# A change to a kernel

A Trainium2 kernel in raw Bass. Each change is traced through the code before it is run; then its result is given, and at the end why.

## The inputs

From the reference program:

~~~python
kernel_name = 'mk_adaln_d1_jaxref_r8_e18a4b'
~~~

The reference program's inputs, by name, type and shape:

~~~text
L0_attn_x: float32 [2, 1024, 256]
L0_attn_Wq: float32 [256, 256]
L0_attn_Wk: float32 [256, 256]
L0_attn_Wv: float32 [256, 256]
L0_attn_Wg1: float32 [256, 16]
L0_attn_Wg2: float32 [16, 256]
L0_attn_bg2: float32 [256]
L0_attn_Wgate: float32 [256, 256]
L0_attn_norm_w: float32 [16]
L0_attn_Wo: float32 [256, 256]
L0_ffn_gate_w: float32 [8, 256]
L0_ffn_expert_fc1: float32 [8, 176, 256]
L0_ffn_expert_fc2: float32 [8, 176, 256]
L0_ffn_expert_proj: float32 [8, 256, 176]
L0_ffn_shared_fc1: float32 [704, 256]
L0_ffn_shared_fc2: float32 [704, 256]
L0_ffn_shared_proj: float32 [256, 704]
L0_ffn_shared_gate_w: float32 [1, 256]
L0_c: float32 [2, 256]
L0_wmod: float32 [256, 1536]
~~~

## The kernel

This version passes the check below. Parts that the changes do not touch are left out, as marked.

~~~python
from contextlib import ExitStack
import concourse.bass as bass
from concourse import mybir
F32 = mybir.dt.float32
U32 = mybir.dt.uint32
I32 = mybir.dt.int32
ALU = mybir.AluOpType
ACT = mybir.ActivationFunctionType
AX_X = mybir.AxisListType.X
P = 128
BATCH, SEQ, HID = 2, 1024, 256
HEADS, HEAD = 16, 16
CHUNK = 64
# ... lines 14 to 16 left out
NE, TOPK, FE, FS = 8, 2, 176, 704
TOK = BATCH * SEQ
KC = HID // P
NTILE = TOK // P
BLK = 512
NBLK = TOK // BLK
BPB = SEQ // BLK
TPB = BLK // P
CPB = BLK // CHUNK
NPAIR = P // 32
FEH = FE // 2
FTS = (FS + P - 1) // P
ETILES = 40
EGRP = 8
XPAIRS = EGRP // 2
XS_ROWS = ETILES * P
HX = HID + 5
NOWHERE = 1 << 20
X_TOK, X_W0, X_TURN, X_DW, X_EXP = range(HID, HX)
# ... lines 36 to 90 stand in the diff
EARLY_UP = 3
SHARED_PARTS += [("U", NBLK - 1, f) for f in range(EARLY_UP)]
FILL_PLACES = [(4, "gates", 1), (4, "half", 1), (4, "second", 1), (4, "norm", 4), (4, "stats", 2), (4, "ln", 3),
               (4, "transposed", 2), (4, "top2", 1), (4, "scatter", len(SHARED_PARTS))]
FILL = {}
for slot_, place_, n_ in FILL_PLACES:
# ... lines 97 to 103 stand in the diff
              router, e_up, e_down, s_up, s_down, out):
    with ExitStack() as ctx:
        def sb(name, shape, dt=F32):
            return ctx.enter_context(nc.sbuf_tensor(name, shape, dt))
        def ps(name, shape):
            return ctx.enter_context(nc.psum_tensor(name, shape, F32))
        def sem(name):
            return ctx.enter_context(nc.semaphore(name))
        xs_dram = nc.dram_tensor("xs_sorted", (XS_ROWS, HX), F32, kind="Internal").ap()
        ys_dram = nc.dram_tensor("ys_tokens", (TOPK * TOK, HID), F32, kind="Internal").ap()
        work = [ps("work0", [P, 512]), ps("work1", [P, 512])]
        at_ps = [ps(f"at_ps{j}", [P, 512]) for j in range(NPAIR)]
        o_ps = [ps("o_even", [P, 512]), ps("o_odd", [P, 512])]
        x_sb = sb("x_sb", [P, NTILE, HID])
# ... lines 118 to 121 left out
        hT = sb("hT", [P, KC, BLK])
        tT = sb("tT", [P, BLK])
        lr_bias = sb("lr_bias", [P, 1])
        za = sb("za", [P, KC, BLK])
        h2T_of = [h2T[:, 0, :, :], h2T[:, 1, :, :], za[:, :, :], hT[:, :, :]]
        ktok = xn2[:, :, :].rearrange("p t (g c) -> p t g c", g=KC)
        gk = sb("gk", [P, KC, BLK])
# ... lines 129 to 133 left out
        def part(n):
            taken[0] += n
            assert taken[0] <= 12288
            return arena[:, taken[0] - n:taken[0]]
# ... lines 138 to 140 left out
        vpad = part(TPB * KC * NPAIR * 64).rearrange("p (t r w) -> p t r w", t=TPB, r=KC * NPAIR)
# ... lines 142 to 165 left out
        tmp = sb("tmp", [P, 2, HID])
        rows = sb("rows", [P, BATCH, 4, HID])
        GA, SB_, CB1, GB = range(4)
# ... lines 169 to 179 left out
        wq_sb, wk_sb, wv_sb, wgate_sb, wo_sb = (sb(n, [P, KC, HID]) for n in
                                                ("wq_sb", "wk_sb", "wv_sb", "wgate_sb", "wo_sb"))
        wg1_sb = sb("wg1_sb", [P, KC, 32])
        wg2_sb = sb("wg2_sb", [P, HID])
# ... lines 184 to 226 left out
        second = sb("second", [P, XPAIRS, 2])
        turned = sb("turned", [P, XPAIRS, 2, 2])
        goal = sb("goal", [P, XPAIRS, 2, 2])
        goal_u = sb("goal_u", [P, ETILES], U32)
        yout = er_pos[:, :, :].rearrange("p a (t c) -> p a t c", t=2)
        ld_x = [sem(f"ld_x{i}") for i in range(NBLK)]
        ld_c, ld_mod, ld_wg, ld_wgate, ld_wv, ld_wk, ld_wq, ld_wo, ld_rout, ld_sh, ld_ex = (
# ... lines 234 to 240 stand in the diff
            sem(n) for n in ("csil_ready", "csilb_ready", "modc_ready", "modr_ready", "rows_ready"))
        ln_var, ln_rstd = [sem("ln1_var"), sem("ln2_var")], [sem("ln1_rstd"), sem("ln2_rstd")]
        xn_ready, ht_ready, tt_ready = sem("xn_ready"), sem("ht_ready"), sem("tt_ready")
        zabs_done, zmin_done, zln_done = sem("zabs_done"), sem("zmin_done"), sem("zln_done")
        r_ready, gbase_ready = sem("r_ready"), sem("gbase_ready")
        neg_ready, pos_ready, fac_ready = sem("neg_ready"), sem("pos_ready"), sem("fac_ready")
        sg_ready, v_ready, kh_ready, qeo_ready, qf_ready = (
            sem(n) for n in ("sg_ready", "v_ready", "kh_ready", "qeo_ready", "qf_ready"))
        ktok_ready, kvin_ready, state_ready, decay_ready, tst_ready = (
            sem(n) for n in ("ktok_ready", "kvin_ready", "state_ready", "decay_ready", "tst_ready"))
        at_full, atm_ready, set_used = (sem(n) for n in ("at_full", "atm_ready", "set_used"))
        ms_full = sem("ms_full")
        sq_ready, mln_done, rms_ready, m_ready, y_ready = (
            sem(n) for n in ("sq_ready", "mln_done", "rms_ready", "m_ready", "y_ready"))
        woev_done, x1_ready, h2tok_ready, h2T_ready = (
            sem(n) for n in ("woev_done", "x1_ready", "h2tok_ready", "h2T_ready"))
        logit_ready, sge_ready, sgate_ready = sem("logit_ready"), sem("sge_ready"), sem("sgate_ready")
        silu_done, hs_ready, shev_done = sem("silu_done"), sem("hs_ready"), sem("shev_done")
        picked_ready, rank_full, rank_read, dlog_ready, pexp_ready, posu_ready, texp_ready = (
            sem(n) for n in ("picked_ready", "rank_full", "rank_read", "dlog_ready", "pexp_ready", "posu_ready",
                             "texp_ready"))
        xs_ready, ld_xt, xt_full, xT_ready, up_full, esilu_done, h_ready = (
            sem("xs_ready"), [sem(f"ld_xt{i}") for i in range(XPAIRS)], sem("xt_full"), sem("xT_ready"),
            sem("up_full"), sem("esilu_done"), sem("h_ready"))
        hTp_full, hTe_ready, down_full, y_out, ys_stored = (
            sem("hTp_full"), sem("hTe_ready"), sem("down_full"), sem("y_out"), [sem(f"ys_st{i}") for i in range(4)])
        goal_ready, texp1_ready, tok_ready = sem("goal_ready"), sem("texp1_ready"), sem("tok_ready")
        ld_y = [sem(f"ld_y{i}") for i in range(NBLK)]
        comb_done, out_stored = sem("comb_done"), [sem(f"out_stored{i}") for i in range(TPB)]
        def released(key):
            kind, blk, j = key
            return {
# ... lines 273 to 285 stand in the diff
                "SB": [(hs_ready, FTS * blk + j + 1)],
# ... lines 287 to 293 stand in the diff
            def __init__(self, eng, s):
                self.eng, self.s, self.n = eng, s, 0
            def did(self, ins):
                self.n += 1
                ins.then_inc(self.s, 1)
                return self.n
            def sync(self):
                self.eng.wait_ge(self.s, self.n)
        block = ctx.enter_context(nc.Block())
        @block.sync
        def _(sp):
            sp.dma_start(x_sb[:, 0:TPB, :], x[0:BLK, :].rearrange("(t p) c -> p t c", p=P)).then_inc(ld_x[0], 16)
# ... lines 306 to 310 left out
            sp.wait_ge(zero_ready, 3)
            sp.dma_start(wg1_sb[:, :, 0:LOWR], wg1.rearrange("(k p) n -> p k n", p=P)).then_inc(ld_wg, 16)
            for j in range(NPAIR):
                sp.dma_start(wg2_sb[32 * j:32 * j + LOWR, :], wg2).then_inc(ld_wg, 16)
# ... lines 315 to 328 left out
            for k in range(KC):
                up_rows = s_up[k * P:(k + 1) * P, :].rearrange("p (a f) -> p a f", a=2)
                sp.dma_start(sup_sb[:, k, :, :], up_rows[:, :, 0:(FTS - 1) * P]).then_inc(ld_sh, 16)
                sp.dma_start(sup_tail[:, k, :].rearrange("p (a f) -> p a f", a=2),
                             up_rows[:, :, (FTS - 1) * P:FS]).then_inc(ld_sh, 16)
            sp.dma_start(sdn_sb[:, 0:FTS - 1, :],
                         s_down[0:(FTS - 1) * P, :].rearrange("(f p) n -> p f n", p=P)).then_inc(ld_sh, 16)
            sp.dma_start(sdn_sb[0:FS - (FTS - 1) * P, FTS - 1, :], s_down[(FTS - 1) * P:FS, :]).then_inc(ld_sh, 16)
            sp.wait_ge(zero_ready, 5)
# ... lines 338 to 363 left out
            for t in range(NTILE):
                sp.wait_ge(comb_done, t + 1)
                sp.dma_start(out[t * P:(t + 1) * P, :], x_sb[:, t, :]).then_inc(out_stored[t % TPB], 16)
# ... lines 367 to 369 left out
        def _(pool):
            g = nc.gpsimd
            steps = Steps(pool, pool_step)
            g.memset(wg1_sb[:, :, :], 0.0).then_inc(zero_ready, 1)
            g.memset(wg2_sb[:, :], 0.0).then_inc(zero_ready, 1)
            steps.did(g.memset(lr_bias[:, :], 0.0))
            g.memset(eps_c[:, :], EPS).then_inc(zero_ready, 1)
            steps.did(g.memset(ident[:, :], 0.0))
            steps.sync()
            g.affine_select(out=ident[:, :], in_=ident[:, :], compare_op=ALU.not_equal, fill=1.0,
                            base=0, pattern=[[-1, P]], channel_multiplier=1).then_inc(ident_ready, 1)
# ... lines 381 to 393 left out
            for e in range(2):
                half = causal[CHUNK * e:CHUNK * (e + 1), :, :]
# ... lines 396 to 415 left out
            g.tensor_scalar(qsel[:, :], pmask[:, :].rearrange("p (h v) -> p h v", v=HEAD)[:, :, 0], SCALE, None,
                            ALU.mult).then_inc(const_pool, 1)
            g.memset(vpad, 0.0).then_inc(zero_ready, 1)
            g.memset(atm, 0.0).then_inc(zero_ready, 1)
# ... lines 420 to 423 left out
            for s in range(NBLK + 1):
                if s >= 1:
                    b = s - 1
                    for e in range(2):
# ... lines 428 to 431 left out
                        g.tensor_tensor(m, m, tokens_of_chunks(sg[:, b % 2, :, :], e), ALU.mult).then_inc(m_ready, 1)
                if s < NBLK:
                    for gr in range(KC):
                        pool.wait_ge(qeo_ready, 4 * s + 2 * gr + 2)
                        g.tensor_tensor(qf[:, gr, :].rearrange("p (c l) -> p c l", c=CPB), qeo[:, gr, :, 0, :],
                                        qeo[:, gr, :, 1, :], ALU.add).then_inc(qf_ready, 1)
# ... lines 438 to 442 left out
                    for gr in range(KC):
                        g.tensor_copy(decay[:, gr, :, 1:CPB],
                                      f_all[:, gr, 1:CPB].unsqueeze(1).broadcast_to([P, 32, CPB - 1])).then_inc(decay_ready, 1)
# ... lines 446 to 469 left out
            def goals(q):
# ... lines 471 to 481 left out
                g.tensor_tensor(goal[:, slot, :, :], turned[:, slot, :, :], xt[:, slot, :, X_TOK:X_W0 + 1],
                                ALU.add).then_inc(goal_ready, 2)
# ... lines 484 to 499 left out
        def silu_up(act, a, blk, f):
            m = SH_F[f][1]
            if blk >= 1 and f == 0:
                wait_unit(act, ("SD", blk - 1, 1))
            wait_unit(act, ("SA", blk, f))
            a.activation(hs[0:m, f, :], bank(("SA", blk, f))[0:m, :], ACT.Silu).then_inc(silu_done, 1)
        @block.scalar
        def _(act):
# ... lines 508 to 516 left out
            act.wait_ge(zero_ready, 3)
            def rstd_of(which, n, at):
                act.wait_ge(ln_var[which], n)
                steps.did(a.activation(lnv[:, which, :], mv[:, which, :, 1], ACT.Ln, bias=eps_c[:, 0:1]))
                steps.sync()
                a.activation(rstd[:, which, :], lnv[:, which, :], ACT.Exp, scale=-0.5).then_inc(ln_rstd[which], 1)
            rstd_of(0, 1, 0)
# ... lines 524 to 530 stand in the diff
                        silu_up(act, a, blk, f)
            def evac_h2T(b):
                for k in range(KC):
                    wait_unit(act, ("HT", b, k))
                    a.activation(h2T_of[b][:, k, :], bank(("HT", b, k))[:, :], ACT.Copy).then_inc(h2T_ready, 1)
# ... lines 536 to 539 left out
            def evac_v(s, jj):
                wait_unit(act, ("V", s, jj))
                for t in range(2):
                    ins = a.activation(free_dims(vpad[:, 2 * jj + t, 0, 0:1], [[64, KC * NPAIR], [48, 2], [1, HEAD]]),
                                       bank(("V", s, jj))[:, t * HID:(t + 1) * HID]
                                       .rearrange("p (r h v) -> p r h v", h=2, v=HEAD), ACT.Copy)
                ins.then_inc(v_ready, 1)
            def evac_xT(s):
                row = s // BPB
                for k in range(KC):
                    wait_unit(act, ("XT", s, k))
                    a.activation(hT[:, k, :], bank(("XT", s, k))[:, :], ACT.Identity,
                                 bias=cols[:, 0, k, row:row + 1], scale=cols[:, 1, k, row:row + 1]).then_inc(ht_ready, 1)
            def x_rows(s):
                act.wait_ge(nmr_ready, s)
                for t in range(TPB):
                    ins = a.activation(xn[:, t, :], x_sb[:, s * TPB + t, :], ACT.Identity,
                                       bias=nmr[:, 0, t:t + 1], scale=rstd[:, 0, t:t + 1])
                ins.then_inc(xn_ready, 1)
            def evac_low_rank(s):
                wait_unit(act, ("LR", s, 0))
                if s == 0:
                    act.wait_ge(const_pool, 1)
                a.activation(tT[:, :], bank(("LR", s, 0))[:, :], ACT.Identity,
# ... lines 564 to 571 stand in the diff
                steps.sync()
                a.activation(za[:, :, :], za[:, :, :], ACT.Ln, bias=1.0).then_inc(zln_done, 1)
            def gate_exps(s):
                for gr in range(KC):
                    act.wait_ge(r_ready, 2 * s + gr + 1)
                    if s >= 1 and gr == 0:
                        act.wait_ge(qeo_ready, 4 * s)
                    a.activation(er_neg[:, gr, :], gk[:, gr, :], ACT.Exp, scale=-1.0 / GATE_NORM).then_inc(neg_ready, 1)
                for gr in range(KC):
                    a.activation(er_pos[:, gr, :], gk[:, gr, :], ACT.Exp, scale=1.0 / GATE_NORM).then_inc(pos_ready, 1)
# ... lines 582 to 587 left out
            def out_squares(b):
                act.wait_ge(set_used, 2 * b + 2)
                for e in range(2):
                    if b >= 1:
                        act.wait_ge(y_ready, 2 * b)
                    a.activation(sq[:, e, :], o_ps[e][:, :], ACT.Square).then_inc(sq_ready, 1)
            def out_rms(b):
                for e in range(2):
                    act.wait_ge(ms_full, 2 * b + e + 1)
                    a.activation(sq[:, e, :], at_ps[e][:, :], ACT.Ln, bias=eps_c[:, 0:1]).then_inc(mln_done, 1)
                for e in range(2):
                    act.wait_ge(mln_done, 2 * b + e + 1)
# ... lines 600 to 606 left out
            for s in range(NBLK + 1):
# ... lines 608 to 613 left out
                if s < NBLK:
                    if s >= 2:
                        act.wait_ge(m_ready, 2 * (s - 1))
                    for gr in range(KC):
                        wait_unit(act, ("G", s, gr))
                        a.activation(sg[:, s % 2, gr, :], bank(("G", s, gr))[:, :], ACT.Silu).then_inc(sg_ready, 1)
# ... lines 620 to 623 left out
                if s < NBLK:
                    if b >= 0:
                        act.wait_ge(set_used, 2 * b + 1)
                    else:
                        act.wait_ge(zero_ready, 4)
# ... lines 629 to 651 left out
                if s < NBLK:
                    evac_v(s, 1)
                    for gr in range(KC):
                        wait_unit(act, ("KT", s, gr))
                        a.activation(ktok[:, :, gr, :], bank(("KT", s, gr))[:, :].rearrange("p (t c) -> p t c", t=TPB),
                                     ACT.Copy).then_inc(ktok_ready, 1)
# ... lines 658 to 677 left out
            a.activation(dtop[:, :, :], dtop[:, :, :], ACT.Copy).then_inc(pexp_ready, 1)
# ... lines 679 to 681 left out
            def evac_rows(i, u):
                act.wait_ge(xt_full, i + 1)
                a.activation(xT[:, u % 2, :], at_ps[u % 2][:, 0:KC * P], ACT.Copy).then_inc(xT_ready, 1)
            def expert_silu(i, u):
                act.wait_ge(up_full, i + 1)
                a.activation(esil[:, u % 2, :], at_ps[2 + u % 2][:, 0:FE], ACT.Silu).then_inc(esilu_done, 1)
# ... lines 688 to 723 left out
        def routing_b(dve, v, steps):
# ... lines 725 to 752 left out
            v.tensor_tensor(posf[:, :, :], at_ps[2][:, 0:P].rearrange("p (t e) -> p t e", t=NTILE),
                            base[:, :, :].rearrange("p e t -> p t e"), ALU.add).then_inc(rank_read, 1)
# ... lines 755 to 762 left out
        def _(dve):
# ... lines 764 to 788 left out
            v.tensor_copy(csil_b[:, :, :, :], csil[:, :, :].unsqueeze(3).broadcast_to([P, KC, BATCH, P])).then_inc(csilb_ready, 1)
            ln_rows(0, 1, xn, 0, xn_ready)
            steps.sync()
            wait_unit(dve, ("MODC", 0, 0))
            modc = bank(("MODC", 0, 0))[:, 0:4 * BATCH].rearrange("p (w k b) -> p w k b", w=2, k=KC)
            v.tensor_copy(cols[:, 0, :, :], modc[:, 0, :, :]).then_inc(modc_ready, 1)
            v.tensor_scalar(cols[:, 1, :, :], modc[:, 1, :, :], 1.0, None, ALU.add).then_inc(modc_ready, 1)
            def finish_mod_rows(b):
                dve.wait_ge(modr_ready, 2 * b + 2)
# ... lines 798 to 816 left out
            def mult_up(blk, f):
                m = SH_F[f][1]
                dve.wait_ge(silu_done, FTS * blk + f + 1)
                if f < FTS - 1:
                    wait_unit(dve, ("SB", blk, f))
# ... lines 822 to 824 left out
                v.tensor_tensor(hs[0:m, f, :], linear, hs[0:m, f, :], ALU.mult).then_inc(hs_ready, 1)
            def add_down(blk, jj, into=None):
                wait_unit(dve, ("SD", blk, jj))
# ... lines 828 to 837 left out
                dve.wait_ge(shev_done, 2 * blk + jj + 1)
                steps.sync()
                xv = x_sb[:, blk * TPB + 2 * jj:blk * TPB + 2 * jj + 2, :]
                if into is None:
                    steps.did(v.tensor_tensor(xv, xv, tmp[:, :, :], ALU.add))
                else:
                    v.tensor_tensor(into, xv, tmp[:, :, :], ALU.add).then_inc(comb_done, 2)
            def fill(s, place):
                for kind, blk, i in FILL.get((s, place), ()):
                    (mult_up if kind == "U" else add_down)(blk, i)
            def evac_logits(b):
                tl = slice(b * TPB, (b + 1) * TPB)
                wait_unit(dve, ("RT", b, 0))
                v.tensor_copy(logits[:, tl, :], bank(("RT", b, 0))[:, 0:TPB * NROUT].rearrange("p (t e) -> p t e", t=TPB)
                              ).then_inc(logit_ready, 1)
# ... lines 853 to 859 left out
            def sgate_of(b):
                tl = slice(b * TPB, (b + 1) * TPB)
                dve.wait_ge(sge_ready, b + 1)
                steps.did(v.tensor_scalar(sgate[:, tl], sgate_e[:, tl], 1.0, None, ALU.add))
                steps.sync()
                steps.did(v.reciprocal(sgate[:, tl], sgate[:, tl]))
                steps.sync()
            def z_min(s):
                if s >= 1:
# ... lines 869 to 877 stand in the diff
                steps.did(v.tensor_tensor(gk[:, gr, :], gk[:, gr, :], za[:, gr, :], ALU.subtract))
                steps.sync()
                starts = gk[:, gr, :].rearrange("p (c l) -> p c l", c=CPB)[:, :, 0]
                v.tensor_copy(gbase[:, gr, :], starts).then_inc(gbase_ready, 1)
# ... lines 882 to 884 left out
                v.tensor_tensor_scan(gk[:, gr, :], resets[:, :], gk[:, gr, :], 0.0,
                                     ALU.mult, ALU.add).then_inc(r_ready, 1)
            def mask_scores(n):
                if n >= 2:
                    dve.wait_ge(set_used, n - 1)
                for j in range(NPAIR):
                    dve.wait_ge(at_full, NPAIR * n + j + 1)
                    v.copy_predicated(atm[:, n % 2, j, :], causal[:, :, :].bitcast(U32).rearrange("p r l -> p (r l)"),
                                      at_ps[j][:, :]).then_inc(atm_ready, 1)
            def h2_rows(b):
                ln_rows(1, b + 1, xn2, b * TPB, None)
                steps.sync()
                ht = h2tok[:, b * TPB:(b + 1) * TPB, 0:HID]
                bc = [rows[:, b // BPB, w, :].unsqueeze(1).broadcast_to([P, TPB, HID]) for w in (CB1, SB_)]
                steps.did(v.tensor_tensor(xn2[:, :, :], xn2[:, :, :], bc[0], ALU.mult))
                steps.sync()
                v.tensor_tensor(ht, xn2[:, :, :], bc[1], ALU.add).then_inc(h2tok_ready, 1)
            def gated_out(b):
                for e in range(2):
                    dve.wait_ge(m_ready, 2 * b + e + 1)
                    ov = o_ps[e][:, :].rearrange("p (g t l) -> p g t l", g=KC, t=TPB)
# ... lines 906 to 921 stand in the diff
                if s >= 1:
# ... lines 923 to 931 stand in the diff
                if s % BPB:
                    steps.did(v.tensor_tensor(carry[:, :, :], state[:, 1 - s % 2, :, :, CPB - 1],
                                              f_all[:, :, 0:1].broadcast_to([P, KC, 32]), ALU.mult))
                    steps.sync()
                    steps.did(v.tensor_tensor(kv_in[:, :, :, 0], kv_in[:, :, :, 0], carry[:, :, :], ALU.add))
                    steps.sync()
                if s >= 1:
                    dve.wait_ge(tst_ready, s)
                v.tensor_tensor_scan(state[:, s % 2, :, :, :].rearrange("p g v c -> p (g v c)"),
                                     decay[:, :, :, :].rearrange("p g v c -> p (g v c)"),
                                     kv_in[:, :, :, :].rearrange("p g v c -> p (g v c)"), 0.0,
                                     ALU.mult, ALU.add).then_inc(state_ready, 1)
            dve.wait_ge(const_pool, 1)
            z_min(0)
            for s in range(NBLK + 1):
# ... lines 947 to 949 left out
                if b >= 0:
                    if s == 1:
                        dve.wait_ge(xs_zero, 16 * (ETILES // 4))
                        dve.wait_ge(zero_ready, 5)
# ... lines 954 to 971 left out
                if s < NBLK:
                    for gr in range(KC):
                        wait_unit(dve, ("K", s, gr))
                        dve.wait_ge(neg_ready, 2 * s + gr + 1)
                        v.tensor_tensor(kh[:, gr, :], bank(("K", s, gr))[:, :], er_neg[:, gr, :], ALU.mult).then_inc(kh_ready, 1)
# ... lines 977 to 982 left out
                if s + 1 < NBLK:
                    dve.wait_ge(ln_rstd[0], s + 2)
                    v.scalar_tensor_tensor(out=nmr[:, 0, :], in0=mv[:, 0, :, 0], scalar=-1.0, in1=rstd[:, 0, :],
                                           op0=ALU.mult, op1=ALU.mult).then_inc(nmr_ready, 1)
                if s < NBLK:
                    for gr in range(KC):
                        wait_unit(dve, ("Q", s, gr))
                        dve.wait_ge(pos_ready, 2 * s + gr + 1)
                        for h_ in range(2):
                            v.scalar_tensor_tensor(
                                out=qeo[:, gr, :, h_, :], in0=bank(("Q", s, gr))[:, :].rearrange("p (c l) -> p c l", c=CPB),
                                scalar=qsel[:, h_:h_ + 1], in1=er_pos[:, gr, :].rearrange("p (c l) -> p c l", c=CPB),
# ... lines 995 to 1008 stand in the diff
            fill(NBLK, "ln")
            fill(NBLK, "transposed")
            evac_logits(NBLK - 1)
            top_two(NBLK - 1)
# ... lines 1013 to 1017 left out
            def expert_h(i, u):
                dve.wait_ge(esilu_done, i + 1)
                v.tensor_tensor(esil[:, u % 2, :], at_ps[2 + u % 2][:, FE:2 * FE], esil[:, u % 2, :],
                                ALU.mult).then_inc(h_ready, 1)
            def evac_hT(i, u):
                dve.wait_ge(hTp_full, i + 1)
                v.tensor_copy(hTe[0:FEH, u % 2, :], o_ps[u % 2][0:FEH, 0:2 * P]).then_inc(hTe_ready, 1)
            def evac_y(i, u):
                dve.wait_ge(down_full, i + 1)
                dve.wait_ge(goal_ready, i + 2 - u % 2)
                v.tensor_scalar(yout[:, (u // 2) % 2, u % 2, :], work[u % 2][:, 0:HID],
                                goal[:, (u // 2) % XPAIRS, u % 2, 1:2], None, ALU.mult).then_inc(y_out, 1)
# ... lines 1030 to 1051 left out
            def combine(n):
# ... lines 1053 to 1061 left out
                xv = x_sb[:, t:t + 2, :]
                if t >= NTILE - TPB:
                    steps.did(v.tensor_tensor(xv, y0, xv, ALU.add))
                else:
                    v.tensor_tensor(xv, y0, xv, ALU.add).then_inc(comb_done, 2)
# ... lines 1067 to 1077 left out
        def shared_up(pe, t_, begin, blk, f):
# ... lines 1079 to 1081 left out
            if f == FTS - 1:
# ... lines 1083 to 1086 left out
                ins.then_inc(unit_full, 1)
                return
            for kind, w in (("SA", 0), ("SB", 1)):
# ... lines 1090 to 1093 left out
                ins.then_inc(unit_full, 1)
        def shared_down(pe, t_, begin, blk, jj):
            pe.wait_ge(hs_ready, FTS * (blk + 1))
            o = begin(("SD", blk, jj))
            for t in range(2):
                tk = slice((2 * jj + t) * P, (2 * jj + t + 1) * P)
                for f, (_, m) in enumerate(SH_F):
                    ins = t_.matmul(o[:, t * HID:(t + 1) * HID], hs[0:m, f, tk], sdn_sb[0:m, f, :],
                                    start=(f == 0), stop=(f == FTS - 1))
            ins.then_inc(unit_full, 1)
        @block.tensor
# ... lines 1105 to 1120 stand in the diff
            o = begin(("MODC", 0, 0))
            for w in range(2):
                for h in range(KC):
                    for k in range(KC):
                        c0 = w * HID + h * P
                        ins = t_.matmul(o[:, (w * KC + h) * BATCH:(w * KC + h + 1) * BATCH], wmod_sb[:, k, c0:c0 + P],
                                        csil[:, k, :], start=(k == 0), stop=(k == KC - 1))
            ins.then_inc(unit_full, 1)
# ... lines 1129 to 1137 stand in the diff
                ins.then_inc(modr_full, 1)
            pe.wait_ge(ident_ready, 1)
            def score(n, q, j):
                tl, gr = q // KC, q % KC
                r = slice(32 * j, 32 * j + 32)
                for e in range(2):
                    c = 4 * (n % 2) + 2 * tl + e
                    ins = t_.matmul(at_ps[j][CHUNK * e:CHUNK * (e + 1), q * P:(q + 1) * P],
                                    kh[r, gr, c * CHUNK:(c + 1) * CHUNK],
# ... lines 1147 to 1158 stand in the diff
            def scores_second(b):
                for j in range(NPAIR):
                    pe.wait_ge(atm_ready, NPAIR * 2 * b + j + 1)
                    for q in range(2 * KC):
                        score(2 * b + 1, q, j)
            def o_reg(gr, t):
                return slice((gr * TPB + t) * CHUNK, (gr * TPB + t + 1) * CHUNK)
# ... lines 1166 to 1178 left out
            def from_chunk(b, n):
                pe.wait_ge(atm_ready, NPAIR * (n + 1))
                for tl in range(2):
                    t = 2 * (n % 2) + tl
                    for gr in range(KC):
                        for h in range(2):
                            q = (tl * KC + gr) * P + h * CHUNK
                            for e in range(2):
                                ks = slice(CHUNK * e, CHUNK * (e + 1))
# ... lines 1188 to 1193 left out
            def fill(s, place):
                for kind, blk, i in FILL.get((s, place), ()):
                    (shared_up if kind == "U" else shared_down)(pe, t_, begin, blk, i)
            def transpose_h2(b):
                pe.wait_ge(h2tok_ready, b + 1)
                for k in range(KC):
# ... lines 1200 to 1202 left out
                    ins.then_inc(unit_full, 1)
            def router(b):
# ... lines 1205 to 1210 left out
                ins.then_inc(unit_full, 1)
            def values(s, jj):
# ... lines 1213 to 1218 left out
                ins.then_inc(unit_full, 1)
            def transpose_x(s):
                pe.wait_ge(xn_ready, s + 1)
                for k in range(KC):
                    o = begin(("XT", s, k))
                    for t in range(TPB):
                        ins = t_.transpose(o[:, t * P:(t + 1) * P], xn[:, t, k * P:(k + 1) * P], ident[:, :])
                    ins.then_inc(unit_full, 1)
            def low_rank(s):
                pe.wait_ge(ht_ready, 2 * s + 2)
                o = begin(("LR", s, 0))
                for gr in range(KC):
                    for k in range(KC):
                        r = slice(32 * (2 * gr + k), 32 * (2 * gr + k) + 32)
                        ins = t_.matmul(o[r, :], wg1_sb[:, k, :], hT[:, k, :], start=True, stop=True)
# ... lines 1234 to 1248 stand in the diff
                    t_.matmul(at_ps[e][:, :], bd16[:, :], sq[:, e, :], start=True, stop=True).then_inc(ms_full, 1)
            def key_rows(s):
                for gr in range(KC):
                    o = begin(("KT", s, gr))
                    pe.wait_ge(kh_ready, 2 * s + gr + 1)
                    for t in range(TPB):
                        ins = t_.transpose(o[:, t * P:(t + 1) * P], kh[:, gr, t * P:(t + 1) * P], ident[:, :])
                    ins.then_inc(unit_full, 1)
            def project_out(b, jj):
                if b == 0:
                    pe.wait_ge(rows_ready, 1)
                pe.wait_ge(y_ready, 2 * b + 2)
                o = begin(("WO", b, jj))
                for t in range(2):
                    tk = slice((2 * jj + t) * P, (2 * jj + t + 1) * P)
                    for k in range(KC):
# ... lines 1265 to 1285 stand in the diff
            low_rank(0)
            mod_rows(0, 1)
            gate_logits(0)
# ... lines 1289 to 1314 stand in the diff
                if s < NBLK:
                    if s == 0:
                        pe.wait_ge(ld_wv, 16)
# ... lines 1318 to 1323 stand in the diff
                fill(s, "half")
                if b >= 0:
# ... lines 1326 to 1335 stand in the diff
                if s < NBLK:
                    if s == 0:
                        pe.wait_ge(ld_wq, 16)
                    for gr in range(KC):
                        project(("Q", s, gr), wq_sb, gr, hT)
                    values(s, 1)
                    key_rows(s)
                if s + 1 < NBLK:
                    transpose_x(s + 1)
                if b >= 0:
# ... lines 1346 to 1361 stand in the diff
            fill(NBLK, "transposed")
            router(NBLK - 1)
            fill(NBLK, "top2")
            pe.wait_ge(picked_ready, 1)
            pv = picked[:, :, :].rearrange("p t e -> p (t e)")
            t_.matmul(at_ps[2][:, 0:P], tri[:, :], pv, start=True, stop=True)
            t_.matmul(at_ps[2][:, P:2 * P], ones[:, :], pv, start=True, stop=True).then_inc(rank_full, 1)
# ... lines 1369 to 1430 left out
            pe.wait_ge(mln_done, 2 * NBLK)
# ... lines 1432 to 1474 left out
~~~

## The check

Each version is built for the chip and then run in the instruction-level simulator with its race detector on. The run must end, and the outputs must be finite and agree with the reference within bounds. A version can fail by a data race, a semaphore race, a deadlock, NaN or inf, wrong values, a read of memory that it has not written, or a refusal by the build. The simulator fills memory that was never written with NaN and refuses most reads of bytes that still belong to an earlier tile.

## Change 1, to the kernel above

~~~diff
--- before.py
+++ after.py
@@ -36,55 +36,64 @@
 NROUT = NE + 1
 SCALE = HEAD ** -0.5
 SH_F = [(f * P, min(P, FS - f * P)) for f in range(FTS)]
+BANKS = {("G", 0): 0, ("G", 1): 1, ("V", 0): 0, ("HT", 0): 1, ("HT", 1): 0, ("K", 0): 1, ("RT", 0): 0, ("K", 1): 2,
+         ("Q", 0): 3, ("Q", 1): 1, ("V", 1): 0, ("KT", 0): 2, ("KT", 1): 3, ("XT", 0): 1, ("XT", 1): 0, ("WO", 0): 2,
+         ("LR", 0): 3, ("WO", 1): 1, ("Z", 0): 2, ("Z", 1): 3}
 def unit_order():
-    units = [("MODC", 0, 0)]
-    def both(kind, blk):
-        units.extend([(kind, blk, 0), (kind, blk, 1)])
+    units = [(("MODC", 0, 0), 0)]
+    def put(kind, blk, j):
+        units.append(((kind, blk, j), BANKS[kind, j]))
+    def turn(*keys):
+        for key in keys:
+            units.append((key, 1 - units[-1][1] % 2))
+    def part(kind, blk, i):
+        turn(*([("SD", blk, i)] if kind == "D" else [("SA", blk, i)] + [("SB", blk, i)][:i < FTS - 1]))
     def fill(s, place):
-        for part, blk, i in FILL.get((s, place), ()):
-            units.extend([("SD", blk, i)] if part == "D" else [("SA", blk, i)] + [("SB", blk, i)][:i < FTS - 1])
-    both("XT", 0)
-    units.append(("LR", 0, 0))
-    for s in range(NBLK + 1):
+        for kind, blk, i in FILL.get((s, place), ()):
+            part(kind, blk, i)
+    for kind, j in (("XT", 0), ("XT", 1), ("LR", 0), ("Z", 0), ("Z", 1)):
+        put(kind, 0, j)
+    for s in range(NBLK):
         b, h = s - 1, s - 2
-        if s < NBLK:
-            both("G", s)
-        fill(s, "gates")
-        if s < NBLK:
-            units.append(("V", s, 0))
+        put("G", s, 0)
+        put("G", s, 1)
+        put("V", s, 0)
         if h >= 0:
-            both("HT", h)
+            put("HT", h, 0)
+            put("HT", h, 1)
+        put("K", s, 0)
         if h >= 0:
-            units.append(("RT", h, 0))
-        fill(s, "half")
-        fill(s, "second")
-        if s < NBLK:
-            both("K", s)
-        fill(s, "norm")
-        if s < NBLK:
-            both("Q", s)
-            units.append(("V", s, 1))
-            both("KT", s)
+            put("RT", h, 0)
+        for kind, j in (("K", 1), ("Q", 0), ("Q", 1), ("V", 1), ("KT", 0), ("KT", 1)):
+            put(kind, s, j)
         if s + 1 < NBLK:
-            both("XT", s + 1)
+            put("XT", s + 1, 0)
+            put("XT", s + 1, 1)
         if b >= 0:
-            units.append(("WO", b, 0))
+            put("WO", b, 0)
         if s + 1 < NBLK:
-            units.append(("LR", s + 1, 0))
+            put("LR", s + 1, 0)
         if b >= 0:
-            units.append(("WO", b, 1))
-        if s < NBLK:
-            both("KV", s)
+            put("WO", b, 1)
+        if s + 1 < NBLK:
+            put("Z", s + 1, 0)
+            put("Z", s + 1, 1)
+    fill(NBLK, "gates")
+    turn(("HT", NBLK - 2, 0), ("HT", NBLK - 2, 1), ("RT", NBLK - 2, 0))
+    fill(NBLK, "half")
+    fill(NBLK, "second")
+    fill(NBLK, "norm")
+    turn(("WO", NBLK - 1, 0), ("WO", NBLK - 1, 1))
     fill(NBLK, "stats")
     fill(NBLK, "ln")
-    both("HT", NBLK - 1)
+    turn(("HT", NBLK - 1, 0), ("HT", NBLK - 1, 1))
     fill(NBLK, "transposed")
-    units.append(("RT", NBLK - 1, 0))
+    turn(("RT", NBLK - 1, 0))
     fill(NBLK, "top2")
     fill(NBLK, "scatter")
     for f in range(EARLY_UP, FTS):
-        units.extend([("SA", NBLK - 1, f)] + [("SB", NBLK - 1, f)][:f < FTS - 1])
-    both("SD", NBLK - 1)
+        part("U", NBLK - 1, f)
+    turn(("SD", NBLK - 1, 0), ("SD", NBLK - 1, 1))
     return units
 SHARED_PARTS = [(kind, blk, i) for blk in range(NBLK - 1)
                 for kind, n in (("U", FTS), ("D", 2)) for i in range(n)]
@@ -97,7 +106,9 @@
     FILL[slot_, place_] = SHARED_PARTS[:n_]
     del SHARED_PARTS[:n_]
 UNITS = unit_order()
-TURN = {key: n for n, key in enumerate(UNITS)}
+TURN = {key: n for n, (key, _) in enumerate(UNITS)}
+BANK_OF = dict(UNITS)
+LAST_IN_BANK = {key: next((k for k, w in reversed(UNITS[:n]) if w == at), None) for n, (key, at) in enumerate(UNITS)}
 def free_dims(ap, dims):
     return bass.AP(ap.tensor, ap.offset, [list(ap.ap[0])] + [list(d) for d in dims])
 def adaln_moe(nc, x, cT, wmod, wq, wk, wv, wg1, wg2, bg2, wgate, norm_w, wo,
@@ -234,7 +245,7 @@
             sem(n) for n in ("ld_c", "ld_mod", "ld_wg", "ld_wgate", "ld_wv", "ld_wk", "ld_wq",
                              "ld_wo", "ld_rout", "ld_sh", "ld_ex"))
         xs_zero = sem("xs_zero")
-        const_pool, ident_ready, zero_ready, z_full = sem("const_pool"), sem("ident_ready"), sem("zero_ready"), sem("z_full")
+        const_pool, ident_ready, zero_ready, kv_full = sem("const_pool"), sem("ident_ready"), sem("zero_ready"), sem("kv_full")
         unit_full, modr_full, nmr_ready, ld_modr = sem("unit_full"), sem("modr_full"), sem("nmr_ready"), sem("ld_modr")
         dve_step, act_step, pool_step = sem("dve_step"), sem("act_step"), sem("pool_step")
         csil_ready, csilb_ready, modc_ready, modr_ready, rows_ready = (
@@ -273,13 +284,13 @@
                 "MODC": [(modc_ready, 2)],
                 "XT": [(ht_ready, 2 * blk + j + 1)],
                 "LR": [(tt_ready, blk + 1)],
+                "Z": [(zabs_done, 2 * blk + j + 1), (zmin_done, 2 * blk + j + 1)],
                 "G": [(sg_ready, 2 * blk + j + 1)],
                 "V": [(v_ready, 2 * blk + j + 1)],
                 "K": [(kh_ready, 2 * blk + j + 1)],
                 "WO": [(woev_done, 2 * blk + j + 1)],
                 "Q": [(qeo_ready, 4 * blk + 2 * j + 2)],
                 "KT": [(ktok_ready, 2 * blk + j + 1)],
-                "KV": [(kvin_ready, 2 * blk + j + 1)],
                 "HT": [(h2T_ready, 2 * blk + j + 1)],
                 "RT": [(logit_ready, blk + 1)],
                 "SA": [(silu_done, FTS * blk + j + 1)] if j < FTS - 1 else [(hs_ready, FTS * blk + j + 1)],
@@ -287,7 +298,7 @@
                 "SD": [(shev_done, 2 * blk + j + 1)],
             }[kind]
         def bank(key):
-            return work[TURN[key] % 2]
+            return (work + at_ps[2:])[BANK_OF[key]]
         def wait_unit(eng, key):
             eng.wait_ge(unit_full, TURN[key] + 1)
         class Steps:
@@ -524,7 +535,7 @@
             def evac_mod_rows(b, h):
                 act.wait_ge(modr_full, 2 * b + h + 1)
                 a.activation(rows[:, b, 2 * h:2 * h + 2, :].rearrange("p a n -> p (a n)"),
-                             at_ps[h][:, :], ACT.Copy).then_inc(modr_ready, 1)
+                             (o_ps if b else at_ps)[h][:, :], ACT.Copy).then_inc(modr_ready, 1)
             def fill(s, place):
                 for kind, blk, f in FILL.get((s, place), ()):
                     if kind == "U":
@@ -564,8 +575,8 @@
                              bias=lr_bias[:, 0:1]).then_inc(tt_ready, 1)
             def z_abs(s):
                 for gr in range(KC):
-                    act.wait_ge(z_full, 2 * s + gr + 1)
-                    a.activation(za[:, gr, :], at_ps[2 + gr][:, :], ACT.Abs).then_inc(zabs_done, 1)
+                    wait_unit(act, ("Z", s, gr))
+                    a.activation(za[:, gr, :], bank(("Z", s, gr))[:, :], ACT.Abs).then_inc(zabs_done, 1)
             def softplus(s):
                 act.wait_ge(zabs_done, 2 * s + 2)
                 steps.did(a.activation(za[:, :, :], za[:, :, :], ACT.Exp, scale=-1.0))
@@ -869,9 +880,8 @@
                     dve.wait_ge(pos_ready, 2 * s)
                     dve.wait_ge(fac_ready, 2 * s)
                 for gr in range(KC):
-                    dve.wait_ge(z_full, 2 * s + gr + 1)
-                    dve.wait_ge(zabs_done, 2 * s + gr + 1)
-                    v.tensor_scalar(gk[:, gr, :], at_ps[2 + gr][:, :], 0.0, None, ALU.min).then_inc(zmin_done, 1)
+                    wait_unit(dve, ("Z", s, gr))
+                    v.tensor_scalar(gk[:, gr, :], bank(("Z", s, gr))[:, :], 0.0, None, ALU.min).then_inc(zmin_done, 1)
             def log_gate(s, gr):
                 dve.wait_ge(zln_done, s + 1)
                 dve.wait_ge(zmin_done, 2 * s + gr + 1)
@@ -906,16 +916,15 @@
                     yv = yT[:, :, :].rearrange("p g (t h l) -> p g t h l", t=TPB, h=2)[:, :, :, e, :]
                     v.tensor_tensor(yv, ov, sq[:, e, :].rearrange("p (g t l) -> p g t l", g=KC, t=TPB),
                                     ALU.mult).then_inc(y_ready, 1)
-            def add_out(b):
-                for jj in range(2):
-                    wait_unit(dve, ("WO", b, jj))
-                    steps.sync()
-                    ga2 = rows[:, b // BPB, GA, :].unsqueeze(1).broadcast_to([P, 2, HID])
-                    v.tensor_tensor(tmp[:, :, :], bank(("WO", b, jj))[:, :].rearrange("p (t c) -> p t c", t=2), ga2,
-                                    ALU.mult).then_inc(woev_done, 1)
-                    dve.wait_ge(woev_done, 2 * b + jj + 1)
-                    xv = x_sb[:, b * TPB + 2 * jj:b * TPB + 2 * jj + 2, :]
-                    steps.did(v.tensor_tensor(xv, xv, tmp[:, :, :], ALU.add))
+            def add_out(b, jj):
+                wait_unit(dve, ("WO", b, jj))
+                steps.sync()
+                ga2 = rows[:, b // BPB, GA, :].unsqueeze(1).broadcast_to([P, 2, HID])
+                v.tensor_tensor(tmp[:, :, :], bank(("WO", b, jj))[:, :].rearrange("p (t c) -> p t c", t=2), ga2,
+                                ALU.mult).then_inc(woev_done, 1)
+                dve.wait_ge(woev_done, 2 * b + jj + 1)
+                xv = x_sb[:, b * TPB + 2 * jj:b * TPB + 2 * jj + 2, :]
+                steps.did(v.tensor_tensor(xv, xv, tmp[:, :, :], ALU.add))
                 steps.sync()
             def next_state(s):
                 dve.wait_ge(fac_ready, 2 * s + 2)
@@ -923,9 +932,9 @@
                     steps.sync()
                 kv_v = kv_in[:, :, :, :].rearrange("p g v (t h) -> p g t h v", h=2)
                 for e in range(2):
-                    wait_unit(dve, ("KV", s, e))
+                    dve.wait_ge(kv_full, 2 * s + e + 1)
                     fl = f_last[:, :, :].rearrange("p g (t h) -> p g t h", h=2)[:, :, :, e]
-                    v.tensor_tensor(kv_v[:, :, :, e, :], bank(("KV", s, e))[:, 0:256].rearrange("p (g t v) -> p g t v", g=KC, t=TPB),
+                    v.tensor_tensor(kv_v[:, :, :, e, :], at_ps[e][:, 0:256].rearrange("p (g t v) -> p g t v", g=KC, t=TPB),
                                     fl.unsqueeze(3).broadcast_to([P, KC, TPB, 32]), ALU.mult).then_inc(kvin_ready, 1)
                 dve.wait_ge(kvin_ready, 2 * s + 2)
                 dve.wait_ge(decay_ready, 2 * s + 2)
@@ -995,14 +1004,17 @@
                                 op0=ALU.mult, op1=ALU.mult).then_inc(qeo_ready, 1)
                 if b >= 0:
                     gated_out(b)
-                    add_out(b)
+                    add_out(b, 0)
                 else:
                     finish_mod_rows(0)
+                if s < NBLK:
+                    next_state(s)
+                if b >= 0:
+                    add_out(b, 1)
+                else:
                     scale_wo()
                 if s + 1 < NBLK:
                     z_min(s + 1)
-                if s < NBLK:
-                    next_state(s)
             ln_stats(1, (NBLK - 1) * TPB)
             fill(NBLK, "stats")
             h2_rows(NBLK - 1)
@@ -1105,16 +1117,17 @@
         def _(pe):
             t_ = nc.tensor
             def begin(key):
-                n = TURN[key]
-                if n >= 2:
-                    for s, val in released(UNITS[n - 2]):
+                if LAST_IN_BANK[key]:
+                    for s, val in released(LAST_IN_BANK[key]):
                         pe.wait_ge(s, val)
                 return bank(key)
-            def project(key, w, gr, rhs):
+            def project(key, w, gr, rhs, between=lambda: None):
                 o = begin(key)
                 for k in range(KC):
                     ins = t_.matmul(o[:, :], w[:, k, gr * P:(gr + 1) * P], rhs[:, k, :],
                                     start=(k == 0), stop=(k == KC - 1))
+                    if k < KC - 1:
+                        between()
                 ins.then_inc(unit_full, 1)
             pe.wait_ge(csil_ready, 1)
             pe.wait_ge(ld_mod, 16)
@@ -1129,9 +1142,7 @@
             pe.wait_ge(csilb_ready, 1)
             def mod_rows(b, h):
                 pe.wait_ge(ld_modr, 16)
-                if b >= 1:
-                    pe.wait_ge(modr_ready, 2 * (b - 1) + h + 1)
-                o = at_ps[h]
+                o = (o_ps if b else at_ps)[h]
                 for k in range(KC):
                     ins = t_.matmul(o[:, :], csil_b[:, k, b, :], wmod_sb[:, k, (h + 1) * 512:(h + 2) * 512],
                                     start=(k == 0), stop=(k == KC - 1))
@@ -1147,12 +1158,14 @@
                                     qeo[r, gr, c, :, :].rearrange("p h l -> p (h l)"), start=True, stop=True)
                 if q == 2 * KC - 1:
                     ins.then_inc(at_full, 1)
-            def scores_first(b):
-                for q in range(2 * KC):
+            def scores_first(b, first_q, last_q):
+                for q in range(first_q, last_q):
                     for j in range(NPAIR):
+                        if q == 0 and j == 0:
+                            pe.wait_ge(kvin_ready, 2 * b + 2)
                         if q == 0 and j == KC:
-                            pe.wait_ge(zabs_done, 2 * b + 2)
-                            pe.wait_ge(zmin_done, 2 * b + 2)
+                            pe.wait_ge(zabs_done, 2 * min(b + 2, NBLK))
+                            pe.wait_ge(zmin_done, 2 * min(b + 2, NBLK))
                         if b >= 1 and q == 0:
                             pe.wait_ge(atm_ready, NPAIR * (2 * b - 1) + j + 1)
                         score(2 * b, q, j)
@@ -1234,15 +1247,11 @@
                 ins.then_inc(unit_full, 1)
             def gate_logits(s):
                 pe.wait_ge(tt_ready, s + 1)
-                if s == 1:
-                    pe.wait_ge(zabs_done, 2)
-                    pe.wait_ge(zmin_done, 2)
-                elif s >= 2:
-                    pe.wait_ge(atm_ready, 2 * NPAIR * (s - 1))
+                o = [begin(("Z", s, gr)) for gr in range(KC)]
                 for gr in range(KC):
                     r = slice(64 * gr, 64 * gr + 64)
-                    t_.matmul(at_ps[2 + gr][:, :], wg2_sb[r, gr * P:(gr + 1) * P], tT[r, :], start=True, stop=True
-                              ).then_inc(z_full, 1)
+                    t_.matmul(o[gr][:, :], wg2_sb[r, gr * P:(gr + 1) * P], tT[r, :], start=True, stop=True
+                              ).then_inc(unit_full, 1)
             def mean_squares(b):
                 for e in range(2):
                     pe.wait_ge(sq_ready, 2 * b + e + 1)
@@ -1265,21 +1274,24 @@
                         ins = t_.matmul(o[:, t * HID:(t + 1) * HID], yT[:, k, tk], wo_sb[:, k, :],
                                         start=(k == 0), stop=(k == KC - 1))
                 ins.then_inc(unit_full, 1)
-            def key_values(s):
-                pe.wait_ge(ktok_ready, 2 * s + 2)
-                pe.wait_ge(v_ready, 2 * s + 2)
-                for e in range(2):
-                    o = begin(("KV", s, e))
-                    ks = slice(CHUNK * e, CHUNK * (e + 1))
-                    for gr in range(KC):
-                        for t in range(TPB):
-                            reg = slice((gr * TPB + t) * 32, (gr * TPB + t + 1) * 32)
-                            for j in range(NPAIR):
-                                r = slice(32 * j, 32 * j + 32)
-                                ins = t_.matmul(o[r, reg], ktok[ks, t, gr, r],
-                                                free_dims(vpad[ks, t, gr * NPAIR + j, 0:1], [[48, 2], [1, HEAD]]),
-                                                start=True, stop=True)
-                    ins.then_inc(unit_full, 1)
+            def key_values(s, e):
+                if e == 0:
+                    pe.wait_ge(ktok_ready, 2 * s + 2)
+                    pe.wait_ge(v_ready, 2 * s + 2)
+                    if s == 0:
+                        pe.wait_ge(modr_ready, 2)
+                    else:
+                        pe.wait_ge(mln_done, 2 * s)
+                ks = slice(CHUNK * e, CHUNK * (e + 1))
+                for gr in range(KC):
+                    for t in range(TPB):
+                        reg = slice((gr * TPB + t) * 32, (gr * TPB + t + 1) * 32)
+                        for j in range(NPAIR):
+                            r = slice(32 * j, 32 * j + 32)
+                            ins = t_.matmul(at_ps[e][r, reg], ktok[ks, t, gr, r],
+                                            free_dims(vpad[ks, t, gr * NPAIR + j, 0:1], [[48, 2], [1, HEAD]]),
+                                            start=True, stop=True)
+                ins.then_inc(kv_full, 1)
             transpose_x(0)
             mod_rows(0, 0)
             pe.wait_ge(ld_wg, 16 * (NPAIR + 3))
@@ -1289,26 +1301,28 @@
             pe.wait_ge(const_pool, 1)
             for s in range(NBLK + 1):
                 b, h = s - 1, s - 2
+                if b >= 0:
+                    pe.wait_ge(kh_ready, 2 * b + 2)
+                    pe.wait_ge(qeo_ready, 4 * b + 4)
                 if s < NBLK:
                     if s == 0:
                         pe.wait_ge(ld_wgate, 16)
                     project(("G", s, 0), wgate_sb, 0, hT)
-                if b >= 0:
-                    pe.wait_ge(kh_ready, 2 * b + 2)
-                    pe.wait_ge(qeo_ready, 4 * b + 4)
-                    if b >= 1:
-                        pe.wait_ge(mln_done, 2 * b)
+                    if b >= 0:
+                        scores_first(b, 0, KC)
+                        project(("G", s, 1), wgate_sb, 1, hT, between=lambda: scores_first(b, KC, 2 * KC))
                     else:
-                        pe.wait_ge(modr_ready, 2 * BATCH)
-                    scores_first(b)
-                if s < NBLK:
-                    project(("G", s, 1), wgate_sb, 1, hT)
+                        project(("G", s, 1), wgate_sb, 1, hT)
+                else:
+                    scores_first(b, 0, 2 * KC)
                 fill(s, "gates")
                 if b >= 0:
                     pe.wait_ge(qf_ready, 2 * b + 2)
                     pe.wait_ge(tst_ready, b + 1)
                     if b >= 1:
                         pe.wait_ge(y_ready, 2 * b)
+                    else:
+                        pe.wait_ge(modr_ready, 2 * BATCH)
                     from_state(b)
                     scores_second(b)
                     from_chunk(b, 2 * b)
@@ -1318,6 +1332,11 @@
                     values(s, 0)
                 if h >= 0:
                     transpose_h2(h)
+                if s < NBLK:
+                    if s == 0:
+                        pe.wait_ge(ld_wk, 16)
+                    project(("K", s, 0), wk_sb, 0, hT)
+                if h >= 0:
                     if h == 0:
                         pe.wait_ge(ld_rout, 16)
                     router(h)
@@ -1326,10 +1345,7 @@
                     from_chunk(b, 2 * b + 1)
                 fill(s, "second")
                 if s < NBLK:
-                    if s == 0:
-                        pe.wait_ge(ld_wk, 16)
-                    for gr in range(KC):
-                        project(("K", s, gr), wk_sb, gr, hT)
+                    project(("K", s, 1), wk_sb, 1, hT)
                 if b >= 0:
                     mean_squares(b)
                 fill(s, "norm")
@@ -1346,16 +1362,18 @@
                     project_out(b, 0)
                 else:
                     mod_rows(1, 0)
+                if s < NBLK:
+                    key_values(s, 0)
                 if s + 1 < NBLK:
                     low_rank(s + 1)
+                if s < NBLK:
+                    key_values(s, 1)
                 if b >= 0:
                     project_out(b, 1)
                 else:
                     mod_rows(1, 1)
                 if s + 1 < NBLK:
                     gate_logits(s + 1)
-                if s < NBLK:
-                    key_values(s)
             fill(NBLK, "stats")
             fill(NBLK, "ln")
             transpose_h2(NBLK - 1)
~~~

### Trace

1. Hunks in order.
- `BANKS` and `unit_order`: each unit gets a bank in 0..3. Z joins and KV leaves. `turn` alternates banks 0/1 in the tail.
- `BANK_OF` and `LAST_IN_BANK`: replace parity and `UNITS[n - 2]`.
- Semaphores: `z_full` goes and `kv_full` comes. `released` gains Z and drops KV.
- `bank`: `work + at_ps[2:]`, so banks 2 and 3 are `at_ps[2]` and `at_ps[3]`.
- `evac_mod_rows`, `mod_rows`: batch 1 uses `o_ps`, and one modr_ready wait goes.
- `z_abs`, `z_min`: wait on the unit. `z_min` loses its `zabs_done` wait.
- `add_out`: one half per call. `next_state`: reads `at_ps[e]`, and runs between the halves.
- `begin`, `project`, `scores_first`, `gate_logits`, `key_values`: new waits, banks and a `between` hook.
- PE loop: K0 goes before the router, scores go inside G1, and key_values is split around low_rank.

2. Does the `unit_full` order match UNITS? The PE issues MODC, XT0, XT1, LR, Z0, Z1, then per s: G0, G1, V0, HT0, HT1, K0, RT, K1, Q0, Q1, V1, KT0, KT1, XT(s+1), WO0, LR(s+1), WO1, Z(s+1). The list has the same order. At s=4 it is fill, HT(2), RT(2), fills, WO(3), on both sides. `kv_full` counts separately, 2 per s, so 8 in all. `FILL_PLACES` has only s=4, so dropping fills from earlier iterations loses nothing.

3. Bank reuse, s=0. MODC is in bank 0 and XT1 waits `modc_ready` 2. LR is in bank 3, and Z1 waits `tt_ready` 1. K1 (bank 2) waits Z0, with zabs and zmin at 1. Q0 (bank 3) waits Z1, with both at 2. KT0 waits `kh_ready` 2, KT1 waits `qeo_ready` 2, and LR(1) waits `ktok_ready` 2. Z0(1) waits KT0 and Z1(1) waits LR(1).

4. Scores share banks 2 and 3 without being units. For s=2, b=1: scores_first at j=2 waits `2 * min(b + 2, NBLK)` = 6, which is Z(2) read. Does K1(2) overwrite scores that the mask still reads? from_chunk(1, 3) stands before K1 and waits `pe.wait_ge(atm_ready, NPAIR * (n + 1))` = 16, so all masks of chunk 3 are done.

5. Last trip, b=3. There is no Z(4), so the last unit in bank 2 is WO(2, 0), which needs `woev_done` 5. The wait is min(5, 4)*2 = 8, about Z(3) only. What orders WO? `pe.wait_ge(kvin_ready, 2 * b + 2)` = 8 comes at q=0, j=0. DVE reaches next_state(3) only after add_out(2, 0), which itself waits `woev_done` 5, so WO(2, 0) has been read. Bank 3 last held KT1, and key_values(3, 0) waited `ktok_ready` 8.

6. Banks `at_ps[0]` and `at_ps[1]`. key_values(0) waits `modr_ready` 2, covering the batch-0 rows. key_values(s) for s=2 waits `mln_done` 4, covering mean_squares(1). Scores then wait `kvin_ready`, so the removed mln wait is implied. For `o_ps`, the batch-1 rows are read before `modr_ready` 4, which PE awaits before from_state(0). Scores masks for the previous chunk precede mean_squares.

7. Accumulation: G1 opens in bank 1, and after k=0 scores run for q=2..3 in the at_ps banks. No score clears the bits of bank 1. In scores_first(b, 2, 4) no q==0 wait is needed, since scores_first(b, 0, 2) executed them. The kv matmuls are each a complete start/stop group in one row tile per bank e.

8. K0 moved: may DVE overwrite `kh` while scores read it? K0 follows scores_second(b) on PE. The Trainium skill's TensorE page states matmuls complete in program order, so unit K0 full means those reads ended. `kh` is safe.

9. Deadlock through the new order? next_state(s) waits kv_full 2s+1 and 2s+2. PE needs, before the second, low_rank(s+1): `ht_ready` and `ktok_ready`, both from ACT, neither needing add_out(b, 1). WO1 (bank 1) waits XT0's `ht_ready`. G1(s+1) waits woev of WO1, which DVE reaches after next_state. K0 waits `h2T_ready` of HT0, an evacuation the router already needed. V1 waits `logit_ready`. The omitted ACT and DVE lines hide exact positions; no printed cycle appears.

10. `add_out` halves share `tmp`. The second starts with `steps.sync()`, and the first already ended with one. next_state touches kv_in, carry and state, not `tmp`. `yT` is untouched between them.

11. Z reads. ACT runs `wait_unit(act, ("Z", s, gr))`, then Abs from `bank(("Z", s, gr))`. DVE runs `wait_unit(dve, ("Z", s, gr))`, then `tensor_scalar` with min from that same full bank. The removed line was `dve.wait_ge(zabs_done, 2 * s + gr + 1)`. Is there another order? For s=0, gr=0, both engines are released by the same `unit_full` value, TURN+1 = 5. DVE's other wait, `const_pool`, says nothing of ACT. For s=1, `pos_ready` 2 and `fac_ready` 2 concern block 0's exponentials, before Abs of Z(1). ACT has no wait on `zmin_done` in `z_abs`. The PE's Z release awaits both readers, but only afterwards.

12. Does read against read matter? The outputs differ (`za`, `gk`), so no bytes conflict. The Trainium skill's PSUM page, however, counts ScalarE-read with VectorE-read on one bank and quadrant as a collision, measured on every execute, with wrong data for the readers. Both reads cover 128 partitions of one 2 KiB bank, about 512 elements each. In the printed readers of other shared banks, such as `mult_up` after `silu_done` and `expert_h` after `esilu_done`, the two engines are ordered.

13. Weighing: bank rotation, kv placement and the last-trip WO hazard close. The open pair is Abs and min on bank 2 for Z(0, 0), met in the prologue and repeated for every block. The forecast is a PSUM bank conflict, reported as a race. The remaining doubt is whether the detector counts two reads.

Verdict before the run: it fails with a data race (chance of passing: 35 in 100).

### Result

The version failed with a data race.

~~~text
PsumBankConflict: PSUM bank conflict (core 0): Activation READ(at_ps2) and the earlier DVE READ(at_ps2) both use PSUM bank 4, partitions 0-31, and nothing orders them: the earlier instruction is DVE instruction #17 and engine Activation is only synchronized with DVE instructions through #16.
Prior Instruction I-1332 : DVE TensorScalarPtr wait:S[unit_full]>=5 out=[dt.float32@gk_set:[[1024, 128], [1, 512]]] in=[dt.float32@at_ps2_set:[[512, 128], [1, 512]], 0] op0=AluOpType.min reverse0=False op1=AluOpType.bypass reverse1=False apply_transpose=False is_tensor_scalar_addr=False is_scalar_tensor_tensor=False is_tensor_tensor_scan=False negate_second_output=False  update:S[zmin_done]++1
Current Instruction I-869 : ACT Activation wait:S[unit_full]>=5 out=[dt.float32@za_set:[[1024, 128], [1, 512]]] in=[dt.float32@at_ps2_set:[[512, 128], [1, 512]], 0, 1, 0] func=ActivationFunctionType.Abs  update:S[zabs_done]++1
~~~

## Trying a fix

Step 11 found this fault. `at_ps2` is bank 2 of `BANKS`, PSUM bank 4 in the message: the DVE `min` and the ACT `Abs` both wait only for `unit_full` 5. `z_min` has to regain the `zabs_done` wait; no other printed unit has two unordered readers.

~~~diff
--- before.py
+++ after.py
@@ -882,4 +882,5 @@
                 for gr in range(KC):
                     wait_unit(dve, ("Z", s, gr))
+                    dve.wait_ge(zabs_done, 2 * s + gr + 1)
                     v.tensor_scalar(gk[:, gr, :], bank(("Z", s, gr))[:, :], 0.0, None, ALU.min).then_inc(zmin_done, 1)
             def log_gate(s, gr):
~~~

The count `2 * s + gr + 1` covers exactly the `Abs` of the same unit, so every DVE read follows the ACT read in banks 2 and 3. `z_abs` waits for no `zmin_done`, so no cycle appears in the printed lines. The early stop may have hidden a later fault, in the moved `key_values` or the `o_ps` rows, but the traced waits cover those; left-out ACT positions remain the doubt. Chance of passing: 87 in 100.

The patched version passed the check.

The pass confirms that the restored wait closes the reported pair and that no later fault was hidden in the simulator; the patched version was not run on a chip. The patch cures the fault: it gives up only the freedom of the `min` to start before its group's `Abs` ends, and keeps the bank rotation and split `key_values`. The forecast says itself that left-out ACT positions were a doubt.

## Why change 1 failed

The rule is in the message and on the Trainium skill's PSUM page: two engines may not use one bank and quadrant together, even when both read. Before the change, `dve.wait_ge(zabs_done, 2 * s + gr + 1)` kept the two reads apart.

A chip would be harmed if the reads overlap: that page reports an error status, and mostly wrong data for colliding readers. Two reads released by one semaphore value likely overlap.

The trace in hindsight. Steps 11 and 12 decided it, and both hold: the first found the lost order between the two readers, the second the rule that two reads of a bank collide. The doubt left in step 13, whether the detector counts two reads, is settled: it does. The closures of steps 3 to 10 on bank rotation, last-trip WO and order of `add_out` and `next_state` fit the pass of the patched version, which differs by one line, in the simulator only. Step 9 rested partly on left-out ACT and DVE lines, as it said itself.

To carry over. When a change drops a wait between two engines that read the same PSUM bank, check that another wait still orders the reads. A shared "full" semaphore releases both at once, and two reads of one bank and quadrant by different engines conflict when nothing orders them, even though no bytes change.
